# A change to a kernel

A Trainium2 kernel in raw Bass. Each change is traced through the code before it is run; then its result is given, and at the end why.

## The inputs

The reference program's inputs, by name, type and shape:

~~~text
x: float32 [625, 512]
src: int32 [20625]
dst: int32 [20625]
L0_gnn_t0: float32 [1]
L0_gnn_mw1_0: float32 [512, 1024]
L0_gnn_mb1_0: float32 [1024]
L0_gnn_mlg_0: float32 [1024]
L0_gnn_mlb_0: float32 [1024]
L0_gnn_mw2_0: float32 [1024, 512]
L0_gnn_mb2_0: float32 [512]
L0_gnn_t1: float32 [1]
L0_gnn_mw1_1: float32 [512, 1024]
L0_gnn_mb1_1: float32 [1024]
L0_gnn_mlg_1: float32 [1024]
L0_gnn_mlb_1: float32 [1024]
L0_gnn_mw2_1: float32 [1024, 512]
L0_gnn_mb2_1: float32 [512]
L0_gnn_t2: float32 [1]
L0_gnn_mw1_2: float32 [512, 1024]
L0_gnn_mb1_2: float32 [1024]
L0_gnn_mlg_2: float32 [1024]
L0_gnn_mlb_2: float32 [1024]
L0_gnn_mw2_2: float32 [1024, 512]
L0_gnn_mb2_2: float32 [512]
L0_gnn_lng_1: float32 [512]
L0_gnn_lnb_1: float32 [512]
L0_gnn_lng_2: float32 [512]
L0_gnn_lnb_2: float32 [512]
L0_gnn_cw: float32 [1536, 512]
L0_gnn_cb: float32 [512]
L0_mix_Wq: float32 [512, 512]
L0_mix_bq: float32 [512]
L0_mix_Wk: float32 [512, 512]
L0_mix_bk: float32 [512]
L0_mix_Wv: float32 [512, 512]
L0_mix_bv: float32 [512]
L0_mix_Wp: float32 [512, 512]
L0_mix_bp: float32 [512]
L0_mix_gamma_q: float32 [1]
L0_mix_beta_q: float32 [1]
L0_mix_gamma_k: float32 [1]
L0_mix_beta_k: float32 [1]
L0_mix_qG1: float32 [64, 64]
L0_mix_qG2: float32 [64, 64]
L0_mix_kG1: float32 [64, 64]
L0_mix_kG2: float32 [64, 64]
L0_ffn_router_w: float32 [64, 512]
L0_ffn_bias: float32 [64]
L0_ffn_shared_w_gate: float32 [2, 256, 512]
L0_ffn_shared_w_up: float32 [2, 256, 512]
L0_ffn_shared_w_down: float32 [2, 512, 256]
L0_ffn_w_gate: float32 [64, 256, 512]
L0_ffn_w_up: float32 [64, 256, 512]
L0_ffn_w_down: float32 [64, 512, 256]
~~~

## The kernel

This version passes the check below. Parts that the changes do not touch are left out, as marked.

~~~python
from contextlib import ExitStack
import concourse.bass as bass
from concourse import mybir
F32 = mybir.dt.float32
F32R = mybir.dt.float32r
BF16 = mybir.dt.bfloat16
F16 = mybir.dt.float16
I32 = mybir.dt.int32
ACT = mybir.ActivationFunctionType
ALU = mybir.AluOpType
AX = mybir.AxisListType
RMAX = bass.bass_isa.ReduceOp.max
N = 625
T = 125
NT = N // T
D = 512
H = 1024
P = 128
# ... lines 19 to 23 left out
EDGES = 20625
CH = EDGES // T
G = 5
NG = CH // G
# ... lines 28 to 40 left out
NW = 63
LIFT = 40.0
# ... lines 43 to 48 left out
COL_LG, COL_LB, COL_BQ, COL_BK, COL_S = 0, 24, 48, 52, 56
def gps_kernel(nc, x, src, dst, cols, rows, w1, w2, cw, wmix, gmix, router, rbias, shared, experts, out):
    xn2 = nc.dram_tensor("xn2_scratch", (N, D), F32, kind="Internal").ap()
    yrow = nc.dram_tensor("yrow_scratch", (N * WIDE, D), F32, kind="Internal").ap()
    with ExitStack() as ctx:
        base = [16512]
        def sb(name, shape, dt, at=None):
            size = {F32: 4, F32R: 4, I32: 4, BF16: 2, F16: 2}[dt]
            for s in shape[1:]:
                size *= s
            if at is None:
                at = base[0]
                base[0] += -(-size // 32) * 32
                assert base[0] <= 229344, (name, base[0])
            return nc.alloc_sbuf_tensor_at(name, shape, dt, offset=at)
        def cut(o, n):
            return slice(o, o + n)
        sems = {}
        def S(name):
            if name not in sems:
                sems[name] = ctx.enter_context(nc.semaphore(name))
            return sems[name]
        RG_WORDS = 5008 + 8192 + 4096 + 10240 + 6250
        rg_at = base[0]
        RG = sb("split_operands", [P, RG_WORDS], F32R)
# ... lines 74 to 97 left out
        EX = pair(o_e, NT, D, p=T)
        EM = pair(o_e + 5120, NT, D, p=T)
        AT_hi = rg(o_at, NT, N, p=T)
        AT_lo = rg(o_at + 3125, NT, N, p=T)
# ... lines 102 to 110 left out
        XF = pair(o_at, KD, N)
        RW = sb("router_weights", [P, KD, E], F32, at=rg_at + 4 * (o_at + 5000))
# ... lines 113 to 116 left out
        RING = [sb(f"expert_weights{r}", [P, WE], F32, at=rg_at + 4 * o) for r, o in enumerate(ring_at)]
        GU_lo = [sb(f"gate_up_lo{r}", [P, WA], F32R, at=rg_at + 4 * o) for r, o in enumerate(ring_at)]
        GU_hi = [rg(o_xt + WA * i, WA) for i in range(2)]
        XO = sb("x_out", [T, NT, D], F32)
        XC = sb("x_cur", [T, NT, D], F32)
        fg_at = base[0]
        FG = sb("work", [P, 13312], F32)
        def fg(o, *dims, p=P):
            n = 1
            for q in dims:
                n *= q
            v = FG[0:p, o:o + n]
            if len(dims) == 2:
                v = v.rearrange("p (a b) -> p a b", a=dims[0])
            if len(dims) == 3:
                v = v.rearrange("p (a b c) -> p a b c", a=dims[0], b=dims[1])
            return v
        HN = fg(0, NT, D, p=T)
        STG = [fg(2560 + 2048 * i, 2048) for i in range(2)]
        BC1_all = fg(6656, H)
        BC2_all, BCG_all, BCB_all = [fg(7680 + 512 * i, D) for i in range(3)]
        BC1, BC2, BCG, BCB = [v[0:T] for v in (BC1_all, BC2_all, BCG_all, BCB_all)]
        YY = [fg(9216 + 1024 * i, H, p=T) for i in range(2)]
        RR = fg(11264, 8 * T)
        EE = [fg(11264 + 512 * i, D, p=T) for i in range(2)]
        EP = [fg(12288 + 512 * i, D, p=T) for i in range(2)]
        LN = fg(12288, D, p=T)
        LN2 = fg(12800, D, p=T)
        DEN = [LN, LN2]
        MT = [fg(9216 + 1024 * i, 512) for i in range(2)]
        MT2 = [fg(9728 + 1024 * i, 512) for i in range(2)]
        MT3 = [fg(11264 + 512 * i, 512) for i in range(2)]
        PREP = sb("adjacency_prep", [P, 2154], F32, at=rg_at + 4 * (o_at + 4096))
        iota_i = PREP[0:T, 0:N + 1].bitcast(I32)
        gidx_i = PREP[0:1, cut(626, 2 * CH)].rearrange("p (a b) -> p a b", a=2).bitcast(I32)
        gidx = PREP[0:1, cut(956, 2 * CH)].rearrange("p (a b) -> p a b", a=2)
        member = PREP[0:T, cut(1286, 2 * CH)].bitcast(BF16)
# ... lines 154 to 161 stand in the diff
        srci = fg(8544, CH, p=T).bitcast(I32)
        dsti = fg(8712, CH, p=T).bitcast(I32)
        adj = fg(9216, 2, N, p=T)
        zero_b = FG[0:T, 8880:9136].bitcast(BF16)
        MRP, KEY = [fg(320 * i, NT, E, p=T) for i in range(2)]
        ones_e = fg(640, E, p=T)
        SHO = [fg(1024 + 512 * i, D, p=T) for i in range(2)]
        KEYT = fg(5632, N, p=E)
        TBL = fg(6272, 120, p=E)
        LOG, MSK, KRK = [fg(9240 + 320 * i, NT, E, p=T) for i in range(3)]
        GATK = fg(12320, NT, TOPK, p=T)
        PICK = fg(4096, NT, E, p=T)
        SIL = [fg(7720 + 256 * i, F, p=P) for i in range(2)]
        HG = [fg(8232 + 256 * i, F, p=P) for i in range(2)]
        HTF = [fg(8744 + 256 * i, 2 * CAP) for i in range(2)]
        XEP = sb("expert_x", [P, 4 * KD * CAP], F32R, at=fg_at + 4 * 5632)
        XE = [[XEP[:, cut(KD * CAP * (2 * i + part), KD * CAP)] for part in range(2)] for i in range(2)]
        XG = [fg((10216, 2048)[i // 4] + 512 * (i % 4), D, p=CAP) for i in range(AHEAD)]
        OS = [fg(0 + 512 * i, D, p=CAP) for i in range(4)]
        YL = [rg(o, NT, D, p=T).bitcast(F32) for o in (11152, 11152 + NT * D, 29584)] + [XC] + [
            rg(ring_at[r], NT, D, p=T).bitcast(F32) for r in (4, 5)]
        ident = sb("ident", [P, P], F32)
        colp = sb("colp", [P, NW], F32)
        gb = sb("gb", [P, 8], F32)
# ... lines 186 to 191 stand in the diff
        st_m = sb("st_m", [T, 2, 6], F32)
        mv_m = sb("mv_m", [T, 4], F32)
# ... lines 194 to 201 stand in the diff
        RBC_all = sb("router_bias", [P, E], F32)
        RBC = RBC_all[0:T]
        nid_i = sb("nid_i", [T, NT], I32)
        nid = sb("nid", [T, NT], F32)
        r8 = sb("r8", [T, NT, 8], F32)
        rsm = sb("rsm", [T, 4, NT], F32)
        rden = sb("rden", [T, 8], F32)
        ps = ctx.enter_context(nc.psum_tensor("ps", [P, 8, 512], F32))
        pe, dve, act, pool, sp = nc.tensor, nc.vector, nc.scalar, nc.gpsimd, nc.sync
        def f(ap):
            return ap.bitcast(F32)
# ... lines 213 to 243 left out
        def v1(ins):
            vstep[0] += 1
            ins.then_inc(S("vector_step"), 1)
            dve.wait_ge(S("vector_step"), vstep[0])
        astep = [0]
        def a1(ins):
            astep[0] += 1
            ins.then_inc(S("scalar_step"), 1)
            act.wait_ge(S("scalar_step"), astep[0])
# ... lines 253 to 262 left out
        def piece(name, source, parts, free=None):
            plan.append((name, source, parts, free))
# ... lines 265 to 269 left out
        piece("wp", wmv[3], WMB, ("kt_ps", 8))
        for L in range(NL):
# ... lines 272 to 281 left out
        order = {n: i for i, (n, _, _, _) in enumerate(plan)}
        def staged(i):
            parts = plan[i][2][0]
            n = 1
            for q in parts.shape[1:]:
                n *= q
            v = STG[i % 2][:, 0:n]
            return v.rearrange("p (k n) -> p k n", k=parts.shape[1])
        def split_hi(name):
            i = order[name]
            act.wait_ge(S(f"stage_in{i % 2}"), 16 * (i // 2 + 1) + (16 if i >= order["g"] and i % 2 == order["g"] % 2 else 0))
# ... lines 293 to 295 left out
            act.activation(plan[i][2][0], staged(i), ACT.Copy).then_inc(S("weight_hi"), 1)
        def split_lo(name, q):
            i = order[name]
            q.wait_ge(S("weight_hi"), i + 1)
            if i:
                q.wait_ge(S("weight_lo"), i)
            q.tensor_tensor(plan[i][2][1], staged(i), f(plan[i][2][0]), ALU.subtract).then_inc(S("weight_lo"), 1)
        def split_lo_part(name, c, n):
            i = order[name]
            if c == 0:
                pool.wait_ge(S("weight_hi"), i + 1)
                pool.wait_ge(S("weight_lo"), i)
            hi, lo = plan[i][2]
            w = hi.shape[2] * hi.shape[1] // n
            per = hi.shape[2] // w
            v = [a[:, c // per, cut(c % per * w, w)] for a in (lo, staged(i), f(hi))]
            last = pool.tensor_tensor(v[0], v[1], v[2], ALU.subtract)
            if c == n - 1:
# ... lines 314 to 319 stand in the diff
            xv = x.rearrange("(t p) f -> p t f", p=T)
            sp.dma_start(XO[0:112, 0:2, :], xv[0:112, 0:2, :]).then_inc(S("x_in"), 16)
            def load(name):
                i = order[name]
                if i >= 2:
                    sp.wait_ge(S("weight_lo"), i - 1)
# ... lines 326 to 335 left out
            sp.dma_start(colp[:], cols).then_inc(S("first_rows_in"), 16)
# ... lines 337 to 343 left out
            for n in ("g", "wq", "wp"):
                load(n)
            sp.dma_start(RBC_all[:], rbias.partition_broadcast(P)).then_inc(S("rbias_in"), 16)
            sp.wait_ge(S("vector_consts"), 1)
# ... lines 348 to 350 left out
            sp.wait_ge(S("adj_lo"), NT)
# ... lines 352 to 420 left out
        def _(eng):
# ... lines 422 to 425 left out
            pool.iota(iota_i, pattern=[[1, N + 1]], base=0, channel_multiplier=0).then_inc(S("iota"), 1)
            pool.iota(gidx_i, pattern=[[int(FAR) + 1, 2], [1, CH]], base=-int(FAR), channel_multiplier=0).then_inc(S("iota"), 1)
            pool.iota(nid_i[:], pattern=[[T, NT]], base=0, channel_multiplier=1).then_inc(S("iota"), 1)
            pool.memset(f(XT[0][:, :, N:TP]), 0.0)
            pool.memset(f(XT[1][:, :, N:TP]), 0.0)
# ... lines 431 to 437 left out
            for t in range(NT):
                for part in range(2):
                    last = pool.memset(f(VV[part][:, t, :]).rearrange("p (c n) -> p c n", c=KD)[:, :, 0:130:129], 1.0 - part)
            last.then_inc(S("pool_consts"), 1)
            for t in range(2, NT):
# ... lines 443 to 448 stand in the diff
            g1(pool.tensor_tensor(BC2, BC2, BC1[:, D:H], ALU.add))
            for t in range(NT):
                pool.tensor_tensor(XO[:, t, :], XO[:, t, :], BC2, ALU.add).then_inc(S("x_rows"), 1)
# ... lines 452 to 459 stand in the diff
                    pool.wait_ge(S("mlp_rstd"), n + 1)
                    g1(pool.tensor_tensor(mv_m[:, 3:4], mv_m[:, 0:1], mv_m[:, 2:3], ALU.mult))
                    pool.tensor_tensor(mv_m[:, 3:4], zero_c[:], mv_m[:, 3:4], ALU.subtract).then_inc(S("mlp_nmr"), 1)
                def out_rstd(i):
                    if L:
                        rsqrt(mv_o[:, 2:3], mv_o[:, 1:2], 1, "out_var", NT * (L - 1) + i + 1, "out_rstd")
                def add_x(d):
                    pool.wait_ge(S("quot"), NT * L + d + 1)
                    pool.tensor_tensor(HN[:, d, :], HN[:, d, :], XC[:, d, :], ALU.add).then_inc(S("h"), 1)
# ... lines 469 to 507 left out
            def shared_add(n):
                t = n % NT
                pool.wait_ge(S("shared_sb"), n + 1)
                pool.tensor_tensor(XO[:, t, :], XO[:, t, :], SHO[n % 2], ALU.add).then_inc(S("shared_add"), 1)
# ... lines 512 to 526 left out
            last_token = pool.to_reg(N - 1)
            last_row = pool.to_reg(N * WIDE - 1)
            def gather(e):
                if e >= AHEAD:
                    pool.wait_ge(S("xe_ps"), e - AHEAD + 1)
                pool.indirect_dma_start(XG[e % AHEAD], None, xn2, bass.IndirectOffsetOnAxis(ap=tok_i[:, e:e + 1], axis=0),
                                        bounds_check=last_token, oob_is_err=False).then_inc(S(f"xg_in{e % AHEAD}"), 16)
            def scatter(e):
                pool.wait_ge(S("scaled"), e + 1)
                pool.indirect_dma_start(yrow, bass.IndirectOffsetOnAxis(ap=row_i[:, e:e + 1], axis=0), OS[e % 4], None,
# ... lines 537 to 546 left out
        def _(eng):
# ... lines 548 to 550 left out
            def tr_hi(t):
                act.wait_ge(S("xt_tr"), t + 1)
                act.activation(XT[0][:, :, cut(t * T, T)], ps[:, t % 2, 0:KD * T].rearrange("p (k n) -> p k n", k=KD),
                               ACT.Copy).then_inc(S("xt_hi"), 1)
            def v_hi(t):
                act.wait_ge(S("v_sb"), t + 1)
                act.activation(values(VV[0], t), by_pair(MT[t % 2]), ACT.Copy).then_inc(S("v_hi"), 1)
# ... lines 558 to 574 left out
            def proj_sb(u):
# ... lines 576 to 581 left out
                act.activation(MT2[u % 2][:, 0:nn], ps[:, 4 + u % 2, 0:nn], ACT.Identity,
                               bias=gb[:, cut((0 if q else 4) + c, 1)],
                               scale=colp[:, cut(COL_S + (0 if q else 2), 1)]).then_inc(S("kt_sb"), 1)
            def proj_hi(u):
# ... lines 586 to 590 left out
                act.activation(KT[0][:, c, cut(n0, nn)], MT2[u % 2][:, 0:nn], ACT.Copy).then_inc(S("kt_hi"), 1)
# ... lines 592 to 594 left out
            def pk_scale(t):
# ... lines 596 to 598 left out
                act.activation(by_pair(MT[t % 2]), phi_k_banks(t)[:, :, 0, :], ACT.Copy, scale=0.125).then_inc(S("pk_a"), 1)
            def pk_square(t):
                act.wait_ge(S("pk_ab"), t + 1)
                a1(act.activation(MT[t % 2][0:T, :], MT3[t % 2][0:T, :], ACT.Square))
                act.activation(PK[0][:, t, :], MT[t % 2][0:T, :], ACT.Copy).then_inc(S("pk_hi"), 1)
            def pq_scale(u):
# ... lines 605 to 608 left out
                act.activation(MT[u % 2][:, 0:nn], ps[:, 2 + u % 2, 0:nn], ACT.Copy, scale=0.125).then_inc(S("pk_a"), 1)
            def pq_square(u):
# ... lines 611 to 613 left out
                a1(act.activation(MT[u % 2][:, 0:nn], MT3[u % 2][:, 0:nn], ACT.Square))
                act.activation(PQ[0][:, c, cut(n0, nn)], MT[u % 2][:, 0:nn], ACT.Copy).then_inc(S("pk_hi"), 1)
# ... lines 616 to 637 left out
            split_hi("wp")
# ... lines 639 to 642 left out
            for h in range(2):
                last = act.activation(kv_block(KV[0], h), kv_part(h), ACT.Copy)
# ... lines 645 to 658 left out
            for t in range(NT):
                act.wait_ge(S("xt_tr"), NT + t + 1)
                act.activation(OT[0][:, :, cut(t * T, T)], ps[:, t % 2, 0:KD * T].rearrange("p (k n) -> p k n", k=KD),
                               ACT.Copy).then_inc(S("xt_hi"), 1)
            def adj_out(j):
                act.wait_ge(S("adj_ps"), j + 1)
                if j >= 2:
# ... lines 666 to 694 stand in the diff
                    n = NT * L + d
                    act.wait_ge(S("agg_ps"), n + 1)
                    if d >= 2:
                        act.wait_ge(S("quot"), n - 1)
                    act.activation(DEN[d % 2], ps[0:T, AGG_BANK[d], :], ACT.Identity, bias=tiny[:]).then_inc(S("den"), 1)
                def h_hi(i):
                    act.wait_ge(S("h_tr"), NT * L + i + 1)
                    act.activation(HT[i % 2][0], ps[:, 4, 0:4 * T], ACT.Copy).then_inc(S("ht_hi"), 1)
                def y_norm(i):
                    act.wait_ge(S("mlp_nmr"), NT * L + i + 1)
                    act.activation(YY[i % 2], YY[i % 2], ACT.Identity, bias=mv_m[:, 3:4], scale=mv_m[:, 2:3]).then_inc(S("y_norm"), 1)
                def relu(i, h):
# ... lines 707 to 711 left out
                    for k in range(4 * h, 4 * h + 4):
                        last = act.activation(RR[:, cut(k * T, T)], ps[:, 2 + h, cut((k % 4) * T, T)], ACT.Relu,
                                              bias=colp[:, cut(COL_LB + 8 * L + k, 1)], scale=colp[:, cut(COL_LG + 8 * L + k, 1)])
                    last.then_inc(S("relu"), 1)
                def r_hi(i):
# ... lines 717 to 721 left out
                    for h in range(2):
                        act.wait_ge(S("relu"), 2 * n + h + 1)
                        act.activation(RT[i % 2][0][:, cut(500 * h, 500)], RR[:, cut(500 * h, 500)], ACT.Copy).then_inc(S("r_hi"), 1)
                def xi_hi(i):
                    act.wait_ge(S("x_tr"), NT * L + i + 1)
                    act.activation(XI[i][0], ps[:, 6, 0:4 * T], ACT.Copy).then_inc(S("xi_hi"), 1)
# ... lines 728 to 753 left out
            def fin_hi(t):
                act.wait_ge(S("xt_tr"), 2 * NT + t + 1)
                act.activation(XF[0][:, :, cut(t * T, T)], ps[:, FT_BANK[t], 0:KD * T].rearrange("p (k n) -> p k n", k=KD),
                               ACT.Copy).then_inc(S("xt_hi"), 1)
# ... lines 758 to 770 left out
            def shared_hi(n):
                act.wait_ge(S("ht_ps"), n + 1)
                act.activation(ST[0], ps[:, 6, 0:2 * T], ACT.Copy).then_inc(S("s_t_hi"), 1)
            def shared_out(n):
# ... lines 775 to 777 left out
                act.activation(SHO[n % 2], ps[0:T, SD_BANK[n % 2], :], ACT.Copy, scale=0.5).then_inc(S("shared_sb"), 1)
            def gate_up_hi(e):
# ... lines 780 to 782 left out
                act.activation(GU_hi[e % 2], RING[e % RINGS][:, 0:WA], ACT.Copy).then_inc(S("weight_hi"), 1)
            def xe_hi(e):
                act.wait_ge(S("xe_ps"), e + 1)
                act.wait_ge(S("gu_ps"), NSH + e - 1)
                act.activation(XE[e % 2][0], ps[:, e % 2, 0:KD * CAP], ACT.Copy).then_inc(S("xe_hi"), 1)
# ... lines 788 to 791 left out
            def scale(e):
# ... lines 793 to 797 left out
                act.activation(OS[e % 4], ps[0:CAP, 6 + e % 2, 0:D], ACT.Copy).then_inc(S("scaled"), 1)
# ... lines 799 to 805 left out
            for v, b, n in ((KEYT[:, 0:4 * T], 1, 4), (KEYT[:, 4 * T:N], 0, 1)):
                act.wait_ge(S("key_ps"), NT)
                act.activation(v, ps[0:E, b, 0:n * T], ACT.Copy, scale=-1.0).then_inc(S("key_sb"), 1)
# ... lines 809 to 818 left out
            for t in range(NT):
                last = act.activation(LOG[:, t, :], LOG[:, t, :], ACT.Exp, bias=rsm[:, 0, cut(t, 1)], accum_out=rsm[:, 1, cut(t, 1)])
# ... lines 821 to 823 left out
            for e in range(E):
# ... lines 825 to 827 left out
                if e >= 1:
                    scale(e - 1)
                if e + 2 < E:
                    xe_hi(e + 2)
            scale(E - 1)
        @block.vector
        def _(eng):
            def row_var(t):
                v1(dve.bn_stats(stats[:, t, 0, :], XO[:, t, :]))
                v1(dve.bn_aggr(mv[:, t, :], stats[:, t, 0, :]))
                dve.tensor_scalar(mv[:, t, 1:2], mv[:, t, 1:2], 1e-5, None, ALU.add).then_inc(S("in_var"), 1)
            def row_norm(t):
                dve.wait_ge(S("in_rstd"), max(t, 1))
                dve.tensor_scalar(XC[:, t, :], XO[:, t, :], mv[:, t, 0:1], rstd[:, cut(t, 1)],
                                  ALU.subtract, ALU.mult).then_inc(S("in_norm"), 1)
            def tr_lo(t):
                dve.wait_ge(S("xt_hi"), t + 1)
                dve.tensor_tensor(XT[1][:, :, cut(t * T, T)], ps[:, t % 2, 0:KD * T].rearrange("p (k n) -> p k n", k=KD),
                                  f(XT[0][:, :, cut(t * T, T)]), ALU.subtract).then_inc(S("xt_lo"), 1)
            def v_sum(t):
# ... lines 848 to 850 left out
                dve.tensor_tensor(MT[t % 2][0:T, :], ps[0:T, 2 + t % 2, :], BC1[:, 0:D], ALU.add).then_inc(S("v_sb"), 1)
            def v_low(t):
                dve.wait_ge(S("v_hi"), t + 1)
                dve.tensor_tensor(values(VV[1], t), by_pair(MT[t % 2]), f(values(VV[0], t)), ALU.subtract).then_inc(S("v_lo"), 1)
            def message(L, t):
                v1(dve.tensor_scalar(HN[:, t, :], XC[:, t, :], 0.0, 1e-7, ALU.max, ALU.add))
                v1(dve.tensor_scalar(LN2 if L else message_z, HN[:, t, :], colp[0:T, cut(COL_S + 4 + L, 1)], -3.0e38, ALU.mult, ALU.max,
                                     accum_out=zmx[:, cut(t, 1)]))
                if t == NT - 1:
# ... lines 860 to 870 stand in the diff
            dve.wait_ge(S("x_in"), 32)
            dve.bn_stats(stats[:, 0, 0, :], XO[:, 0, :])
            v1(dve.bn_stats(stats[:, 1, 0, :], XO[:, 1, :]))
            dve.bn_aggr(mv[:, 0, :], stats[:, 0, 0, :])
            v1(dve.bn_aggr(mv[:, 1, :], stats[:, 1, 0, :]))
            dve.tensor_scalar(mv[:, 0:2, 1], mv[:, 0:2, 1], 1e-5, None, ALU.add).then_inc(S("in_var"), 1)
# ... lines 877 to 896 left out
            dve.tensor_scalar(gb[:, 0:4], colp[:, COL_BQ:COL_BQ + 4], colp[:, COL_S:COL_S + 1], colp[:, COL_S + 1:COL_S + 2], ALU.mult, ALU.add)
            dve.tensor_scalar(gb[:, 4:8], colp[:, COL_BK:COL_BK + 4], colp[:, COL_S + 2:COL_S + 3], colp[:, COL_S + 3:COL_S + 4],
                              ALU.mult, ALU.add).then_inc(S("gb"), 1)
# ... lines 900 to 909 left out
            def proj_lo(u):
# ... lines 911 to 913 left out
                dve.tensor_tensor(KT[1][:, c, cut(n0, nn)], MT2[u % 2][:, 0:nn], f(KT[0][:, c, cut(n0, nn)]),
                                  ALU.subtract).then_inc(S("kt_lo"), 1)
            def pk_mul(t):
                dve.wait_ge(S("pk_a"), t + 1)
                dve.tensor_tensor(by_pair(MT3[t % 2]), phi_k_banks(t)[:, :, 1, :], by_pair(MT[t % 2]), ALU.mult).then_inc(S("pk_ab"), 1)
            def pk_low(t):
                dve.wait_ge(S("pk_hi"), t + 1)
                dve.tensor_tensor(PK[1][:, t, :], MT[t % 2][0:T, :], f(PK[0][:, t, :]), ALU.subtract).then_inc(S("pk_lo"), 1)
            def pq_mul(u):
                nn = HALVES[u // KD][1]
                dve.wait_ge(S("pk_a"), PKU + u + 1)
                dve.tensor_tensor(MT3[u % 2][:, 0:nn], ps[:, u % 2, 0:nn], MT[u % 2][:, 0:nn], ALU.mult).then_inc(S("pk_ab"), 1)
            def pq_low(u):
# ... lines 927 to 929 left out
                dve.tensor_tensor(PQ[1][:, c, cut(n0, nn)], MT[u % 2][:, 0:nn], f(PQ[0][:, c, cut(n0, nn)]),
                                  ALU.subtract).then_inc(S("pk_lo"), 1)
# ... lines 932 to 948 left out
            pk_low(3)
            pk_low(4)
            proj_lo(8)
            proj_lo(9)
            split_lo("wp", dve)
            proj_lo(10)
            proj_lo(11)
            dve.wait_ge(S("edges_in"), 32)
            dve.memset(srcf[:, CH:2 * CH], 0.0)
# ... lines 958 to 963 stand in the diff
                last = dve.tensor_scalar(member[:, cut((j - 1) * CH, CH)], dstf[:, 0:CH], float(T * j), None, ALU.is_ge)
            last.then_inc(S("member"), 1)
            for j in range(NT):
                last = dve.tensor_scalar(gsteps[:, j, :], gidx[:, 1, 0:NG], float(G), None, ALU.mult)
            dve.wait_ge(S("kv_hi"), 1)
            for h in range(2):
                last = dve.tensor_tensor(kv_block(KV[1], h), kv_part(h), f(kv_block(KV[0], h)), ALU.subtract)
# ... lines 971 to 975 left out
            for b in range(2):
                count = ps[0:1, 6 + b, 0:2 * CH].rearrange("p (j n) -> p j n", j=2)
                for v, k, bound, op in ((los, 0, 0.5, ALU.is_gt), (his, 1, T - 0.5, ALU.is_lt)):
                    last = dve.scalar_tensor_tensor(out=v[:, 2 * b:2 * b + 2, :], in0=count, scalar=bound,
                                                    in1=gidx[:, k, :].unsqueeze(1).to_broadcast([1, 2, CH]), op0=op, op1=ALU.mult)
# ... lines 981 to 984 left out
            pq_mul(2)
            pq_low(1)
            proj_lo(15)
            for u in range(3, 7):
                pq_mul(u)
# ... lines 990 to 995 stand in the diff
                v1(dve.tensor_reduce(lohi[:, 1, 0:NT - 1], his, axis=AX.X, op=ALU.max))
                v1(dve.tensor_scalar(lohi[:, 0, :], lohi[:, 0, :], FAR, float(CH - 1), ALU.add, ALU.min))
# ... lines 998 to 1004 stand in the diff
                dve.wait_ge(S("mix_out_ps"), t + 1)
                dve.wait_ge(S("x_rows"), t + 1)
                dve.tensor_tensor(XO[:, t, :], XO[:, t, :], ps[0:T, 2 + t % 2, :], ALU.add).then_inc(S("mix_out_add"), 1)
            for t in range(NT + 1):
                if t < NT:
                    dve.wait_ge(S("attn_ps"), t + 1)
                    den = rden[:].rearrange("p (c h) -> p c h", c=KD)
                    v1(dve.tensor_scalar(den, attn_banks(t)[:, :, 0:130:129], 1e-6, None, ALU.add))
# ... lines 1013 to 1015 left out
                    v1(dve.tensor_tensor(MT3[t % 2][0:T, :].rearrange("p (c h n) -> p c h n", c=KD, h=2),
                                         attn_banks(t)[:, :, 1:129].rearrange("p c (h n) -> p c h n", h=2),
                                         den.unsqueeze(3).to_broadcast([T, KD, 2, 64]), ALU.mult))
                    dve.sem_inc(S("attn"), 1)
                if t == 0:
                    pq_low(7)
                if t >= 1:
                    dve.wait_ge(S("xt_hi"), NT + t)
                    dve.tensor_tensor(OT[1][:, :, cut((t - 1) * T, T)], ps[:, (t - 1) % 2, 0:KD * T].rearrange("p (k n) -> p k n", k=KD),
                                      f(OT[0][:, :, cut((t - 1) * T, T)]), ALU.subtract).then_inc(S("xt_lo"), 1)
# ... lines 1026 to 1031 stand in the diff
                dve.wait_ge(S("adj_hi"), j + 1)
                dve.tensor_tensor(AT_lo[:, 0:3, cut(j * T, T)], ps[0:T, 4, 0:3 * T].rearrange("p (s n) -> p s n", s=3),
# ... lines 1034 to 1053 stand in the diff
            def xi_lo(L, i):
# ... lines 1055 to 1077 stand in the diff
                def quotient(d):
                    n = NT * L + d
                    dve.wait_ge(S("den"), n + 1)
                    v1(dve.reciprocal(DEN[d % 2], DEN[d % 2]))
                    dve.tensor_tensor(HN[:, d, :], ps[0:T, AGG_BANK[d] + 1, :], DEN[d % 2], ALU.mult).then_inc(S("quot"), 1)
                def h_lo(i):
                    dve.wait_ge(S("ht_hi"), NT * L + i + 1)
                    dve.tensor_tensor(HT[i % 2][1], ps[:, 4, 0:4 * T], f(HT[i % 2][0]), ALU.subtract).then_inc(S("ht_lo"), 1)
                def y_half(i, h):
# ... lines 1087 to 1091 left out
                    dve.tensor_tensor(YY[i % 2][:, cut(D * h, D)], ps[0:T, h, :], BC1[:, cut(D * h, D)], ALU.add).then_inc(S("y_sb"), 1)
                    dve.wait_ge(S("y_sb"), 2 * n + h + 1)
                    last = dve.bn_stats(st_m[:, h, :], YY[i % 2][:, cut(D * h, D)])
                    if h:
# ... lines 1096 to 1099 left out
                        dve.tensor_scalar(mv_m[:, 1:2], mv_m[:, 1:2], 1e-5, None, ALU.add).then_inc(S("mlp_var"), 1)
                def x_stats(t):
                    n = NT * L + t
                    dve.wait_ge(S("w2_ps"), n + 1)
                    dve.tensor_tensor(LN if L else XC[:, t, :], ps[0:T, W2_BANK[t], :], BC2, ALU.add).then_inc(S("w2_sb"), 1)
                    dve.wait_ge(S("w2_sb"), n + 1)
                    if L:
                        v1(dve.bn_stats(st_o[:, 0, :], LN))
                        v1(dve.bn_aggr(mv_o[:, 0:2], st_o[:, 0, :]))
                        dve.tensor_scalar(mv_o[:, 1:2], mv_o[:, 1:2], 1e-5, None, ALU.add).then_inc(S("out_var"), 1)
                def x_new(t):
                    if L:
                        dve.wait_ge(S("out_rstd"), NT * (L - 1) + t + 1)
                        v1(dve.scalar_tensor_tensor(out=LN, in0=LN, scalar=mv_o[:, 0:1], in1=BCG, op0=ALU.subtract, op1=ALU.mult))
                        v1(dve.scalar_tensor_tensor(out=LN2, in0=LN, scalar=mv_o[:, 2:3], in1=BCB, op0=ALU.mult, op1=ALU.add))
                        v1(dve.scalar_tensor_tensor(out=XC[:, t, :], in0=LN2, scalar=0.0, in1=XC[:, t, :], op0=ALU.max, op1=ALU.add))
# ... lines 1116 to 1118 left out
                def r_lo(i, h):
                    dve.wait_ge(S("r_hi"), 2 * (NT * L + i) + h + 1)
                    dve.tensor_tensor(RT[i % 2][1][:, cut(500 * h, 500)], RR[:, cut(500 * h, 500)], f(RT[i % 2][0][:, cut(500 * h, 500)]),
                                      ALU.subtract).then_inc(S("r_lo"), 1)
                def fin_stats(t):
# ... lines 1124 to 1126 left out
                    dve.tensor_scalar(mv[:, t, 1:2], mv[:, t, 1:2], 1e-5, None, ALU.add).then_inc(S("fin_var"), 1)
                def fin_norm(t):
                    dve.wait_ge(S("fin_rstd"), t + 1)
                    dve.tensor_scalar(XC[:, t, :], XO[:, t, :], mv[:, t, 0:1], rstd[:, cut(t, 1)],
                                      ALU.subtract, ALU.mult).then_inc(S("fin_norm"), 1)
# ... lines 1132 to 1178 left out
            def fin_lo(t):
                dve.wait_ge(S("xt_hi"), 2 * NT + t + 1)
                dve.tensor_tensor(XF[1][:, :, cut(t * T, T)], ps[:, FT_BANK[t], 0:KD * T].rearrange("p (k n) -> p k n", k=KD),
                                  f(XF[0][:, :, cut(t * T, T)]), ALU.subtract).then_inc(S("xt_lo"), 1)
            def choose(t):
# ... lines 1184 to 1186 left out
                dve.tensor_scalar(rsm[:, 0, cut(t, 1)], r8[:, t, 0:1], -1.0, None, ALU.mult).then_inc(S("log_max"), 1)
# ... lines 1188 to 1191 left out
                dve.scalar_tensor_tensor(out=KEY[:, t, :], in0=KRK[:, t, :], scalar=nid[:, cut(t, 1)], in1=MSK[:, t, :],
                                         op0=ALU.add, op1=ALU.mult).then_inc(S("key"), 1)
            def shared_lo(n):
                dve.wait_ge(S("s_t_hi"), n + 1)
                dve.tensor_tensor(ST[1], ps[:, 6, 0:2 * T], f(ST[0]), ALU.subtract).then_inc(S("s_t_lo"), 1)
            def shared_mul(n):
# ... lines 1198 to 1200 left out
                dve.tensor_tensor(HG[n % 2][0:T, :], ps[0:T, 2 + n % 2, F:2 * F], SIL[n % 2][0:T, :], ALU.mult).then_inc(S("hg"), 1)
# ... lines 1202 to 1257 left out
            dve.tensor_scalar(row_i[:], ps[0:CAP, 5, 0:E], -float(WIDE * WIDE), FIRST * WIDE, ALU.mult, ALU.add).then_inc(S("tables"), 1)
            def gate_up_lo(e):
                dve.wait_ge(S("weight_hi"), len(plan) + e + 1)
                dve.tensor_tensor(GU_lo[e % RINGS][:], RING[e % RINGS][:, 0:WA], f(GU_hi[e % 2]), ALU.subtract).then_inc(S("weight_lo"), 1)
            def xe_lo(e):
                dve.wait_ge(S("xe_hi"), e + 1)
                dve.tensor_tensor(XE[e % 2][1], ps[:, e % 2, 0:KD * CAP], f(XE[e % 2][0]), ALU.subtract).then_inc(S("xe_lo"), 1)
            def gated(e):
                dve.wait_ge(S("silu"), NSH + e + 1)
                dve.wait_ge(S("ht_ps"), NSH + e - 1)
                dve.tensor_tensor(HG[e % 2][0:CAP, :], ps[0:CAP, 2 + e % 2, F:2 * F], SIL[e % 2][0:CAP, :], ALU.mult).then_inc(S("hg"), 1)
# ... lines 1269 to 1318 left out
        def _(eng):
# ... lines 1320 to 1362 left out
            def members():
                pe.wait_ge(S("member"), 1)
                for i in range(2):
                    last = pe.matmul(ps[0:1, 6 + i, 0:2 * CH], ones_b[:, 0:1], member[:, cut(2 * CH * i, 2 * CH)], start=True, stop=True)
# ... lines 1367 to 1377 left out
            def attend(t):
# ... lines 1379 to 1388 left out
                last.then_inc(S("attn_ps"), 1)
# ... lines 1390 to 1443 left out
            weights("wp")
# ... lines 1445 to 1451 left out
            pe.wait_ge(S("vector_consts"), 1)
            parts = [(0, 0, 313), (1, 313, 312)]
            def adj_transpose(j):
                pe.wait_ge(S("adj_sb"), j + 1)
                if j >= 1:
                    pe.wait_ge(S("adj_lo"), j)
                for s in range(NT):
# ... lines 1459 to 1487 stand in the diff
                    a = (AT_hi[:, s, cut(d * T, T)], AT_lo[:, s, cut(d * T, T)])
                    mm3(ps[0:T, b, :], a, sub(EX, A_, s, A_), s == 0, s == NT - 1)
                    last = mm3(ps[0:T, b + 1, :], a, sub(EM, A_, s, A_), s == 0, s == NT - 1)
                    if s == NT - 1:
                        last.then_inc(S("agg_ps"), 1)
                def h_tr(i):
# ... lines 1494 to 1497 left out
                    for k in range(KD):
                        last = pe.transpose(ps[:, 4, cut(k * T, T)], HN[:, i, cut(k * P, P)], ident[0:T, 0:T])
# ... lines 1500 to 1538 left out
                def times_cw(i):
                    n = NT * L + i
                    pe.wait_ge(S("xi_lo"), n + 1)
                    if n >= 1:
                        pe.wait_ge(S("cw_add"), n if CW_BANK[i] == 7 and i < 4 else n - 1)
                    for k in range(KD):
                        last = mm3(ps[0:T, CW_BANK[i], :], sub(XI[i], A_, cut(k * T, T)), sub(CW, A_, k, A_), k == 0, k == KD - 1)
# ... lines 1546 to 1557 stand in the diff
                        pe.wait_ge(S("quot"), NT * L + d - 2)
                    for s in range(NT):
                        aggregate(d, s)
                weights(f"w1_{L}1")
                times_w1(0)
                h_tr(2)
# ... lines 1564 to 1689 left out
            def gate_up(e):
                pe.wait_ge(S("weight_lo"), len(plan) + e + 1)
# ... lines 1692 to 1743 left out
    for L in range(1, NL):
# ... lines 1745 to 1764 left out
~~~

## The check

Each version is built for the chip and then run in the instruction-level simulator with its race detector on. The run must end, and the outputs must be finite and agree with the reference within bounds. A version can fail by a data race, a semaphore race, a deadlock, NaN or inf, wrong values, a read of memory that it has not written, or a refusal by the build. The simulator fills memory that was never written with NaN and refuses most reads of bytes that still belong to an earlier tile.

## Change 1, to the kernel above

~~~diff
--- before.py
+++ after.py
@@ -154,8 +154,9 @@
         message_z = PREP[0:T, cut(1616, D)]
         los, his = [fg(2560 + 700 * i, NT - 1, CH, p=1) for i in range(2)]
         gsteps = fg(3960, NT, NG, p=1)
-        srcf, dstf = [fg(12288 + 2 * CH * i, 2 * CH, p=T) for i in range(2)]
-        iota_h = FG[0:T, 12948:12948 + 313].bitcast(F16)
+        srcf, dstf = [fg(4130 + 2 * CH * i, 2 * CH, p=T) for i in range(2)]
+        iota_h = FG[0:T, 4790:4790 + 313].bitcast(F16)
+        apart = FG[0:T, 5104:5104 + 313].bitcast(F16)
         iota_odd = FG[0:T, 8544:8544 + 126].bitcast(F16).rearrange("p (a n) -> p a n", a=2)
         one_hot_src = FG[0:T, 6656:6656 + G * 313].bitcast(BF16).rearrange("p (g n) -> p g n", g=G)
         one_hot_dst = FG[0:T, 8224:8224 + G * 63].bitcast(BF16).rearrange("p (g n) -> p g n", g=G)
@@ -186,6 +187,7 @@
         mhalf = sb("mhalf", [T, NT], F32)
         tiny = sb("tiny", [T, 1], F32)
         zero_c = sb("zero_c", [T, 1], F32)
+        one_c = sb("one_c", [T, 1], F32)
         stats = sb("stats", [T, NT, 2, 6], F32)
         mv = sb("mv", [T, NT, 2], F32)
         rstd = sb("rstd", [T, NT], F32)
@@ -194,8 +196,8 @@
         st_o = sb("st_o", [T, 1, 6], F32)
         mv_o = sb("mv_o", [T, 4], F32)
         zmx = sb("zmx", [T, NT + 3], F32)
-        lohi = sb("lohi", [1, 2, NT], F32)
-        lohi_i = sb("lohi_i", [1, 2, NT], I32)
+        lohi = sb("lohi", [1, 3, NT], F32)
+        lohi_i = sb("lohi_i", [1, 3, NT], I32)
         ones_b = sb("ones_b", [T, P], BF16)
         tok_i = sb("tok_i", [CAP, E], I32)
         row_i = sb("row_i", [CAP, E], I32)
@@ -314,6 +316,10 @@
                 last.then_inc(S("weight_lo"), 1)
         def weights(name):
             pe.wait_ge(S("weight_lo"), order[name] + 1)
+        def tile_values(q, j):
+            groups = q.value_load(lohi_i[0:1, 1, j:j + 1], min_val=1, max_val=NG - 1)
+            before = q.value_load(lohi_i[0:1, 2, j:j + 1], min_val=0, max_val=(NT - 1) * NG) if j else 0
+            return groups, before
         block = ctx.enter_context(nc.Block())
         @block.sync
         def _(eng):
@@ -443,6 +449,10 @@
                 rsqrt(rstd[:, cut(t, 1)], mv[:, t, 1:2], 1, "in_var", t, "in_rstd")
             pool.wait_ge(S("weight_lo"), order["g"] - 1)
             pool.memset(STG[order["g"] % 2][:, 0:4 * P], 0.0).then_inc(S("stage_zero"), 1)
+            def zmax_all(L):
+                pool.wait_ge(S("zmax"), L + 1)
+                pool.partition_all_reduce(zmx[:, NT + 1:NT + 2], zmx[:, NT:NT + 1], T, RMAX).then_inc(S("zmax_all"), 1)
+            zmax_all(0)
             pool.wait_ge(S("first_rows_in"), 64)
             pool.wait_ge(S("in_norm"), NT)
             pool.wait_ge(S("pk_lo"), PKU + 8)
@@ -452,8 +462,8 @@
             def fin_rstd(t):
                 rsqrt(rstd[:, cut(t, 1)], mv[:, t, 1:2], 1, "fin_var", t + 1, "fin_rstd")
             for L in range(NL):
-                pool.wait_ge(S("zmax"), L + 1)
-                pool.partition_all_reduce(zmx[:, NT + 1:NT + 2], zmx[:, NT:NT + 1], T, RMAX).then_inc(S("zmax_all"), 1)
+                if L:
+                    zmax_all(L)
                 def mlp_rstd(i):
                     n = NT * L + i
                     rsqrt(mv_m[:, 2:3], mv_m[:, 1:2], 1, "mlp_var", n + 1, "mlp_rstd")
@@ -666,29 +676,66 @@
                     act.wait_ge(S("adj_tr"), j - 1)
                 act.activation(adj[:, j % 2, 0:313], ps[0:T, 2 * (j % 2), 0:313], ACT.Copy)
                 act.activation(adj[:, j % 2, 313:N], ps[0:T, 2 * (j % 2) + 1, 0:312], ACT.Copy).then_inc(S("adj_sb"), 1)
-            adj_out(0)
-            for j in range(NT):
-                if j + 1 < NT:
-                    adj_out(j + 1)
+            def exponential(L, s):
+                n = NT * L + s
+                if s >= 2:
+                    act.wait_ge(S("e_lo"), n - 1)
+                act.activation(EE[s % 2], HN[:, s, :], ACT.Exp, scale=colp[0:T, cut(COL_S + 4 + L, 1)],
+                               bias=zmx[:, NT + 2:NT + 3]).then_inc(S("exp"), 1)
+            def weighted_hi(L, s):
+                act.wait_ge(S("em"), NT * L + s + 1)
+                act.activation(EM[0][:, s, :], EP[s % 2], ACT.Copy).then_inc(S("em_hi"), 1)
+            def exponential_hi(L, s):
+                act.wait_ge(S("exp"), NT * L + s + 1)
+                act.activation(EX[0][:, s, :], EE[s % 2], ACT.Copy).then_inc(S("e_hi"), 1)
+            def adj_to_sb(j):
+                act.wait_ge(S("adj_ps"), j + 1)
+                if j >= 2:
+                    act.wait_ge(S("adj_tr"), j - 1)
+                act.activation(adj[:, j % 2, 0:313], ps[0:T, 2 * (j % 2), 0:313], ACT.Copy)
+                act.activation(adj[:, j % 2, 313:N], ps[0:T, 2 * (j % 2) + 1, 0:312], ACT.Copy).then_inc(S("adj_sb"), 1)
+            def adj_to_hi(j):
                 act.wait_ge(S("adj_tr"), j + 1)
                 act.activation(AT_hi[:, 0:3, cut(j * T, T)], ps[0:T, 4, 0:3 * T].rearrange("p (s n) -> p s n", s=3), ACT.Copy)
                 act.activation(AT_hi[:, 3:5, cut(j * T, T)], ps[0:T, 5, 0:2 * T].rearrange("p (s n) -> p s n", s=2),
                                ACT.Copy).then_inc(S("adj_hi"), 1)
+            act.wait_ge(S("zmax_neg"), 1)
+            act.wait_ge(S("attn_ps"), NT)
+            for s in range(2):
+                exponential(0, s)
+            for s in range(2):
+                exponential_hi(0, s)
+            act.wait_ge(S("ranges"), 1)
+            act.wait_ge(S("vector_consts"), 1)
+            def last_of_group(group, lo):
+                act.wait_ge(S("one_hot_free"), group * G + G)
+                a1(act.activation(apart, iota_h, ACT.Abs, scale=-1.0, bias=srcf[:, bass.ds(lo + G - 1, 1)]))
+                act.activation(one_hot_src[:, G - 1, :], apart, ACT.Relu, scale=-1.0, bias=one_c[:]).then_inc(S("last_one_hot"), 1)
+            for j in range(NT):
+                groups, before = tile_values(act, j)
+                lo = act.value_load(lohi_i[0:1, 0, j:j + 1], min_val=0, max_val=CH - 1)
+                last_of_group(before, lo)
+                if j >= 1:
+                    adj_to_sb(j - 1)
+                if j >= 2:
+                    adj_to_hi(j - 2)
+                with act.Fori(1, groups + 1) as q:
+                    last_of_group(before + q, lo + q * G)
+            adj_to_sb(NT - 1)
+            adj_to_hi(NT - 2)
+            weighted_hi(0, 0)
+            adj_to_hi(NT - 1)
+            weighted_hi(0, 1)
             for L in range(NL):
-                act.wait_ge(S("zmax_neg"), L + 1)
-                for t in range(NT + 1):
-                    n = NT * L + t
-                    if t < NT:
-                        if t >= 2:
-                            act.wait_ge(S("e_lo"), n - 1)
-                        act.activation(EE[t % 2], HN[:, t, :], ACT.Exp, scale=colp[0:T, cut(COL_S + 4 + L, 1)],
-                                       bias=zmx[:, NT + 2:NT + 3]).then_inc(S("exp"), 1)
-                    if t >= 1:
-                        act.wait_ge(S("em"), n)
-                        act.activation(EM[0][:, t - 1, :], EP[(t - 1) % 2], ACT.Copy).then_inc(S("em_hi"), 1)
-                    if t < NT:
-                        act.wait_ge(S("exp"), n + 1)
-                        act.activation(EX[0][:, t, :], EE[t % 2], ACT.Copy).then_inc(S("e_hi"), 1)
+                if L:
+                    act.wait_ge(S("zmax_neg"), L + 1)
+                for s in range(0 if L else 2, NT + 1):
+                    if s < NT:
+                        exponential(L, s)
+                    if s >= 1 and (L or s > 2):
+                        weighted_hi(L, s - 1)
+                    if s < NT:
+                        exponential_hi(L, s)
                 for nme in (f"w1_{L}0", f"w1_{L}1"):
                     split_hi(nme)
                 def denominator(d):
@@ -860,11 +907,12 @@
                     dve.tensor_reduce(zmx[:, NT:NT + 1], zmx[:, 0:NT], axis=AX.X, op=ALU.max).then_inc(S("zmax"), 1)
             dve.memset(tiny[:], 1e-37)
             dve.memset(zero_c[:], 0.0)
+            dve.memset(one_c[:], 1.0)
             dve.memset(lohi[:, 0, :], -FAR)
+            dve.memset(lohi[:, 2, :], 0.0)
             dve.memset(lohi[:, 1, :], float(CH))
             dve.memset(zero_b, 0.0).then_inc(S("vector_consts"), 1)
             dve.wait_ge(S("iota"), 3)
-            dve.tensor_copy(iota_h, iota_i)
             dve.tensor_copy(gidx, gidx_i)
             v1(dve.tensor_copy(nid[:], nid_i[:]))
             dve.tensor_scalar(nid[:], nid[:], -1.0, FIRST + 1.0 / WIDE, ALU.mult, ALU.add)
@@ -958,6 +1006,7 @@
             dve.memset(dstf[:, CH:2 * CH], -1.0)
             dve.tensor_copy(srcf[:, 0:CH], srci)
             v1(dve.tensor_copy(dstf[:, 0:CH], dsti))
+            dve.tensor_copy(iota_h, iota_i)
             for j in range(2):
                 dve.tensor_copy(iota_odd[:, j, :], iota_i[:, cut(T * (2 * j + 1), T + 1)])
             for j in range(1, NT):
@@ -990,6 +1039,9 @@
                 pq_low(u - 1)
             pq_mul(7)
             pq_low(6)
+            def zmax_neg(L):
+                dve.wait_ge(S("zmax_all"), L + 1)
+                dve.tensor_scalar(zmx[:, NT + 2:NT + 3], zmx[:, NT + 1:NT + 2], -1.0, LIFT, ALU.mult, ALU.add).then_inc(S("zmax_neg"), 1)
             def tile_ranges():
                 dve.wait_ge(S("member"), 2)
                 dve.tensor_reduce(lohi[:, 0, 1:NT], los, axis=AX.X, op=ALU.min)
@@ -998,7 +1050,10 @@
                 v1(dve.tensor_tensor(lohi[:, 1, :], lohi[:, 1, :], lohi[:, 0, :], ALU.subtract))
                 v1(dve.tensor_tensor(gsteps, gsteps, lohi[:, 1, :].unsqueeze(2).to_broadcast([1, NT, NG]), ALU.is_lt))
                 v1(dve.tensor_reduce(lohi[:, 1, :], gsteps, axis=AX.X, op=ALU.add))
-                v1(dve.tensor_scalar(lohi[:, 1, :], lohi[:, 1, :], 1.0, None, ALU.add))
+                v1(dve.tensor_scalar(lohi[:, 1, :], lohi[:, 1, :], 1.0, None, ALU.max))
+                for j in range(1, NT):
+                    v1(dve.scalar_tensor_tensor(out=lohi[:, 2, j:j + 1], in0=lohi[:, 2, j - 1:j], scalar=1.0, in1=lohi[:, 1, j - 1:j],
+                                                op0=ALU.add, op1=ALU.add))
                 dve.tensor_copy(lohi_i[:], lohi[:]).then_inc(S("ranges"), 1)
                 dve.wait_ge(S("ranges"), 1)
             def mix_add(t):
@@ -1026,6 +1081,7 @@
                 if t >= 2:
                     mix_add(t - 2)
                 if t == 2:
+                    zmax_neg(0)
                     tile_ranges()
             mix_add(NT - 1)
             def adj_low(j):
@@ -1034,20 +1090,42 @@
                                   f(AT_hi[:, 0:3, cut(j * T, T)]), ALU.subtract)
                 dve.tensor_tensor(AT_lo[:, 3:5, cut(j * T, T)], ps[0:T, 5, 0:2 * T].rearrange("p (s n) -> p s n", s=2),
                                   f(AT_hi[:, 3:5, cut(j * T, T)]), ALU.subtract).then_inc(S("adj_lo"), 1)
+            def exp_times_message(L, s):
+                n = NT * L + s
+                dve.wait_ge(S("exp"), n + 1)
+                if s >= 2:
+                    dve.wait_ge(S("em_lo"), n - 1)
+                dve.tensor_tensor(EP[s % 2], EE[s % 2], HN[:, s, :], ALU.mult).then_inc(S("em"), 1)
+            def weighted_lo(L, s):
+                dve.wait_ge(S("em_hi"), NT * L + s + 1)
+                dve.tensor_tensor(EM[1][:, s, :], EP[s % 2], f(EM[0][:, s, :]), ALU.subtract).then_inc(S("em_lo"), 1)
+            def exponential_lo(L, s):
+                dve.wait_ge(S("e_hi"), NT * L + s + 1)
+                dve.tensor_tensor(EX[1][:, s, :], EE[s % 2], f(EX[0][:, s, :]), ALU.subtract).then_inc(S("e_lo"), 1)
+            def one_hots(group, lo, near):
+                for i in range(G):
+                    dve.wait_ge(S("one_hot_free"), group * G + i + 1)
+                    if i < G - 1:
+                        dve.tensor_scalar(one_hot_src[:, i, :], iota_h, srcf[:, bass.ds(lo + i, 1)], None, ALU.is_equal)
+                    dve.tensor_scalar(one_hot_dst[:, i, :], near, dstf[:, bass.ds(lo + i, 1)], None,
+                                      ALU.is_equal).then_inc(S("one_hot"), 1)
             for j in range(NT):
                 near = iota_odd[:, j // 2, :] if j % 2 else iota_h[:, cut(T * j, T + 1)]
+                groups, before = tile_values(dve, j)
                 lo = dve.value_load(lohi_i[0:1, 0, j:j + 1], min_val=0, max_val=CH - 1)
-                steps = dve.value_load(lohi_i[0:1, 1, j:j + 1], min_val=1, max_val=NG)
-                with dve.Fori(0, steps) as q:
-                    for i in range(G):
-                        dve.wait_ge(S(f"one_hot_free{j}"), q * G + i + 1)
-                        dve.tensor_scalar(one_hot_src[:, i, :], iota_h, srcf[:, bass.ds(lo + q * G + i, 1)], None, ALU.is_equal)
-                        dve.tensor_scalar(one_hot_dst[:, i, :], near, dstf[:, bass.ds(lo + q * G + i, 1)], None,
-                                          ALU.is_equal).then_inc(S(f"one_hot{j}"), 1)
+                one_hots(before, lo, near)
+                with dve.Fori(1, groups + 1) as q:
+                    one_hots(before + q, lo + q * G, near)
                 if j >= 2:
                     adj_low(j - 2)
+            exp_times_message(0, 0)
+            exponential_lo(0, 0)
+            exp_times_message(0, 1)
             adj_low(NT - 2)
+            weighted_lo(0, 0)
+            exponential_lo(0, 1)
             adj_low(NT - 1)
+            weighted_lo(0, 1)
             def cw_add(L, t):
                 dve.wait_ge(S("cw_ps"), NT * L + t + 1)
                 dve.tensor_tensor(XO[:, t, :], XO[:, t, :], ps[0:T, CW_BANK[t], :], ALU.add).then_inc(S("cw_add"), 1)
@@ -1055,23 +1133,16 @@
                 dve.wait_ge(S("xi_hi"), NT * L + i + 1)
                 dve.tensor_tensor(XI[i][1], ps[:, 6, 0:4 * T], f(XI[i][0]), ALU.subtract).then_inc(S("xi_lo"), 1)
             for L in range(NL):
-                dve.wait_ge(S("zmax_all"), L + 1)
-                dve.tensor_scalar(zmx[:, NT + 2:NT + 3], zmx[:, NT + 1:NT + 2], -1.0, LIFT, ALU.mult, ALU.add).then_inc(S("zmax_neg"), 1)
                 if L:
+                    zmax_neg(L)
                     xi_lo(L - 1, NT - 1)
-                for t in range(NT + 1):
-                    n = NT * L + t
-                    if t < NT:
-                        dve.wait_ge(S("exp"), n + 1)
-                        if t >= 2:
-                            dve.wait_ge(S("em_lo"), n - 1)
-                        dve.tensor_tensor(EP[t % 2], EE[t % 2], HN[:, t, :], ALU.mult).then_inc(S("em"), 1)
-                    if t >= 1:
-                        dve.wait_ge(S("em_hi"), n)
-                        dve.tensor_tensor(EM[1][:, t - 1, :], EP[(t - 1) % 2], f(EM[0][:, t - 1, :]), ALU.subtract).then_inc(S("em_lo"), 1)
-                    if t < NT:
-                        dve.wait_ge(S("e_hi"), n + 1)
-                        dve.tensor_tensor(EX[1][:, t, :], EE[t % 2], f(EX[0][:, t, :]), ALU.subtract).then_inc(S("e_lo"), 1)
+                for s in range(0 if L else 2, NT + 1):
+                    if s < NT:
+                        exp_times_message(L, s)
+                    if s >= 1 and (L or s > 2):
+                        weighted_lo(L, s - 1)
+                    if s < NT:
+                        exponential_lo(L, s)
                 if L:
                     cw_add(L - 1, NT - 2)
                     cw_add(L - 1, NT - 1)
@@ -1459,29 +1530,33 @@
                     b, q = (4, s) if s < 3 else (5, s - 3)
                     last = pe.transpose(ps[0:T, b, cut(q * T, T)], adj[:, j % 2, cut(s * T, T)], ident[0:T, 0:T])
                 last.then_inc(S("adj_tr"), 1)
+            def count(group):
+                for i in range(G):
+                    pe.wait_ge(S("one_hot"), group * G + i + 1)
+                    if i == G - 1:
+                        pe.wait_ge(S("last_one_hot"), group + 1)
+                    for h, s0, sn in parts:
+                        last = pe.matmul(ps[0:T, 2 * (j % 2) + h, 0:sn], one_hot_dst[:, i, 0:T], one_hot_src[:, i, cut(s0, sn)],
+                                         start=False, stop=False)
+                    last.then_inc(S("one_hot_free"), 1)
             for j in range(NT):
-                steps = pe.value_load(lohi_i[0:1, 1, j:j + 1], min_val=1, max_val=NG)
+                groups, before = tile_values(pe, j)
                 if j >= 2:
                     pe.wait_ge(S("adj_sb"), j - 1)
                 elif j:
                     pe.wait_ge(S("mix_out_add"), NT)
                 for h, s0, sn in parts:
                     last = pe.matmul(ps[0:T, 2 * (j % 2) + h, 0:sn], zero_b[:, 0:T], zero_b[:, 0:sn], start=True, stop=False)
-                last.then_inc(S(f"one_hot_free{j}"), G)
-                with pe.Fori(0, steps) as q:
-                    for i in range(G):
-                        pe.wait_ge(S(f"one_hot{j}"), q * G + i + 1)
-                        for h, s0, sn in parts:
-                            last = pe.matmul(ps[0:T, 2 * (j % 2) + h, 0:sn], one_hot_dst[:, i, 0:T], one_hot_src[:, i, cut(s0, sn)],
-                                             start=False, stop=False)
-                        last.then_inc(S(f"one_hot_free{j}"), 1)
+                if not j:
+                    last.then_inc(S("one_hot_free"), G)
+                count(before)
+                with pe.Fori(1, groups + 1) as q:
+                    count(before + q)
                 for h, s0, sn in parts:
                     last = pe.matmul(ps[0:T, 2 * (j % 2) + h, 0:sn], zero_b[:, 0:T], zero_b[:, 0:sn], start=False, stop=True)
                 last.then_inc(S("adj_ps"), 1)
                 if j >= 1:
                     adj_transpose(j - 1)
-            adj_transpose(NT - 1)
-            pe.wait_ge(S("adj_lo"), NT)
             for L in range(NL):
                 def aggregate(d, s):
                     b = AGG_BANK[d]
@@ -1546,12 +1621,16 @@
                     last.then_inc(S("cw_ps"), 1)
                 if L:
                     pe.wait_ge(S("relu"), 2 * NT * L)
+                if not L:
+                    adj_transpose(NT - 1)
                 for s, d in [(0, 0), (0, 1), (1, 0), (1, 1), (2, 0), (2, 1), (3, 0), (4, 0), (3, 1), (4, 1)]:
                     pe.wait_ge(S("e_lo"), NT * L + s + 1)
                     pe.wait_ge(S("em_lo"), NT * L + s + 1)
                     aggregate(d, s)
                 if L:
                     pe.wait_ge(S("cw_add"), NT * L)
+                else:
+                    pe.wait_ge(S("adj_lo"), NT)
                 for d in range(2, NT):
                     if d >= 3:
                         h_tr(d - 3)
~~~

### Trace

1. Hunks in the diff's order.
 - `srcf`/`dstf` move to FG words 4130..4789 and `iota_h` to 4790..5102. New `apart` takes 5104..5416.
 - New `one_c` [T,1]; `lohi` and `lohi_i` gain a third row.
 - New `tile_values` loads `groups` and `before` into registers.
 - Pool: `zmax_all(0)` moves ahead of the `first_rows_in` wait.
 - ACT: exponentials of layer 0, tiles 0 and 1, move before the adjacency. `last_of_group` builds one-hot slot G-1 through `apart`, semaphores `one_hot_free`, `last_one_hot`, `scalar_step`.
 - DVE: new memsets, later `iota_h` copy, `zmax_neg`, prefix sums in `lohi[:, 2]`, `one_hots`, interleaved exp work.
 - PE: `count`, one shared `one_hot`/`one_hot_free` pair, the last transpose and the `adj_lo` wait moved.

2. Do the moved FG words hit live data? `los`/`his` occupy 2560..3219 and 3260..3919, and `gsteps` 3960..4124. HN ends at 2559. The new block starts at 4130 and lies across STG[0] (2560..4607) and STG[1] (4608..6655). DVE writes `srcf` after `split_lo("wp", dve)`, which waits `weight_lo` for every earlier piece and `weight_hi` for this one. ACT's reads of both stages are therefore finished. The printed sync code waits `adj_lo` NT after loading wp; the loads around it are left out. `one_hot_src` begins at 6656. The printed lines give no overlap.

3. EE is 11264..12287, the same words as MT3. ACT waits `xt_tr` up to 2*NT in its OT copies before the first exponential, so PE has read both MT3 buffers. EP is 12288..13311, which `srcf` has now vacated. `adj` ends at 10465. These moves close. What o_e overlays is left out.

4. Who writes the new names? `one_c` is memset before `vector_consts`, on which ACT waits. `lohi[:, 2, :]` is memset to 0. Then `lohi[2,j] = lohi[2,j-1] + 1 + lohi[1,j-1]`, each under `v1`. With groups 7, 8, 8, 8 the starts are 0, 8, 17, 26, 35, matching groups+1 trips per tile. `iota_h` is written before `ranges`, and ACT waits `ranges`. `iota_i` is still live there because the `iota_odd` copies read it directly after.

5. Slot counters: PE first adds G=5 to `one_hot_free`. DVE for group 0, i=0 waits 1; i=4 waits 5; group 1, i=0 waits 6, given after PE's first count. ACT waits `group*5+5`, so slot 4 of group g is free. PE at i=4 waits `one_hot` 5(g+1) and `last_one_hot` g+1. The last group of tile 4 follows the same formula. Rewriting a slot is ordered against its reader.

6. Is the one-hot value right? Abs(src - iota) is an integer of at most 625, exact in fp16. Relu(1 - that) is 1 on a match and 0 elsewhere, exact in bf16. The padding gives destination -1, so it contributes nothing. Scale and per-partition bias are the ACTIVATE form. ACT writes SBUF only here, so the operands are legal.

7. Can the streams wait in a cycle? ACT at tile 1 runs its first group, then `adj_to_sb(0)`. PE for tile 2 waits `adj_sb` 1, which is then available. PE transposes j-1 after counting j, and ACT's `adj_to_hi(j-2)` needs only `adj_tr` j-1. `adj_transpose(4)` waits `adj_lo` 4, given by DVE's `adj_low(3)`; before it DVE needs only `exp` and `e_hi`, both early. No cycle appears.

8. Does Abs to Relu stay ordered on ACT? Relu reads `apart`, which Abs wrote just before. The ordering is `a1(act.activation(apart, ...))`. The body of `a1` is:
 `astep[0] += 1`
 `ins.then_inc(S("scalar_step"), 1)`
 `act.wait_ge(S("scalar_step"), astep[0])`
 The count is a Python integer, fixed when the instruction is emitted.

9. Now run it. The first `last_of_group(before, lo)` of tile 0 is traced with count K: semaphore K, wait K, ordered. Then `with act.Fori(1, groups + 1) as q` traces its body once, so the wait constant is K+1. Trip q=1: Abs raises K to K+1 and the wait holds Relu correctly. Trip q=2: the semaphore already reads K+1 before Abs completes, so the wait passes at once. Trip q=6: the semaphore is K+5 before Abs, and the constant is still K+1. Nothing holds Relu.

10. Could the loop run only once? `groups` is a register in 1..32. There are 165 columns of edges for five tiles, about 33 each if evenly spread, which gives `is_lt` counts near 6. The average cannot be one trip either, since five tiles must cover 165 columns in steps of five.

11. Does another wait order the pair? `one_hot_free` is waited before Abs, and `last_one_hot` is incremented after Relu. The `ranges` and `vector_consts` waits are earlier. Nothing stands between Abs and Relu but the stale wait. The Trainium skill, on VectorE, states that strict queue order with DRAIN does not make a same-engine read after write safe, and it reports a ScalarE accumulator read stale as the next op's operand. The pair is unordered.

12. The damage also spreads: tile 1's first group has the constant K+2, while the semaphore already stands near K+6. Every later `a1` is satisfied beforehand, including those in `last_of_group` outside the loops. No wait hangs, because values only exceed the constants.

13. Weighing: placement, prefix sums, slot counters and the cross-engine chain close on printed lines. The static `scalar_step` wait inside a run-time loop fails from the second trip on every schedule, leaving the write of `apart` and its read unordered. The increments come from one engine in order, so what is exposed is the memory access. The race detector is expected to report a data race on `apart` before any output is compared.

Verdict before the run: it fails with a data race (chance of passing: 6 in 100).

### Result

The version failed with a data race.

~~~text
RaceCondition: Single-core race (core 0)
WRITE(work_65) without proper synchronization with prior op READ(work_65) which is DVE instruction #84, but this WRITE is only synchronized with DVE instructions through #83.
Prior Instruction I-3186 : DVE TensorTensor wait:S[weight_lo]>=6 out=[dt.float32r@split_operands_49_set+29584:[[33786, 128], [1, 2048]]] in=[dt.float32@work_65_set+2560:[[13312, 128], [1, 2048]], dt.float32@split_operands_49_set+27536:[[33786, 128], [1, 2048]]] op=AluOpType.subtract  update:S[weight_lo]++1
Current Instruction I-3192 : DVE Memset wait:S[edges_in]>=32 out=[dt.float32@work_65_set+4295:[[13312, 125], [1, 165]]] mode=Const constant=0 
~~~

## Trying a fix

DVE #84, the subtraction of `split_lo("wp", dve)`, reads `STG[0]`, words 2560..4607. The change moved `srcf` to 4130, so `dve.memset(srcf[:, CH:2 * CH], 0.0)` writes 4295..4459 inside it. The memset is synchronized with DVE instructions only through #83. Queue order does not complete #84; the memset needs `weight_lo` at `order["wp"] + 1`, which also covers earlier stage readers. Two more orders are missing. Step 9's repeated `a1` needs a semaphore counted by `group`. ACT's slot 4, words 7908..8220, overlaps `BC2`, 7680..8191. DVE's `mix_add` waits for all `x_rows`, but `ranges` comes after `mix_add(0)` only, so Pool may still read `BC2`. ACT needs `x_rows` at `NT` before its first group.

~~~diff
--- before.py
+++ after.py
@@ -708,7 +708,9 @@
             act.wait_ge(S("ranges"), 1)
             act.wait_ge(S("vector_consts"), 1)
+            act.wait_ge(S("x_rows"), NT)
             def last_of_group(group, lo):
                 act.wait_ge(S("one_hot_free"), group * G + G)
-                a1(act.activation(apart, iota_h, ACT.Abs, scale=-1.0, bias=srcf[:, bass.ds(lo + G - 1, 1)]))
+                act.activation(apart, iota_h, ACT.Abs, scale=-1.0, bias=srcf[:, bass.ds(lo + G - 1, 1)]).then_inc(S("apart"), 1)
+                act.wait_ge(S("apart"), group + 1)
                 act.activation(one_hot_src[:, G - 1, :], apart, ACT.Relu, scale=-1.0, bias=one_c[:]).then_inc(S("last_one_hot"), 1)
             for j in range(NT):
@@ -1003,4 +1005,5 @@
             proj_lo(11)
             dve.wait_ge(S("edges_in"), 32)
+            dve.wait_ge(S("weight_lo"), order["wp"] + 1)
             dve.memset(srcf[:, CH:2 * CH], 0.0)
             dve.memset(dstf[:, CH:2 * CH], -1.0)
~~~

The memset now follows the completed `wp` subtraction. Each Relu waits for its own Abs, since group g makes `apart` reach g+1, in and out of the loop. `x_rows` depends on no adjacency work, so ACT's added wait should close no cycle. One semaphore is added where the change dropped several. The remaining risk is the left-out layout under `EX` and the PSUM banks of the first aggregates, now used earlier. Chance of passing: 77 in 100.

The patched version passed the check.

The pass confirms that the reported pair is ordered and that nothing behind it fails this check; the patched version was not run on a chip. It cures the fault. The message gives #83 as the reach of every order ahead of the memset; it does not credit the `edges_in` wait with that reach. The `apart` hunk follows from printed lines. The `x_rows` hunk also rests on PE's left-out lines ahead of its first `one_hot_free` increment, which might already order some of Pool's reads. No run tested either hunk alone, so neither is proven necessary. The `x_rows` wait gives up any overlap of ACT's first group with Pool's last `BC2` additions. The printed lines show no further place to mend.

## Why change 1 failed

The deciding rule comes from the message: under this check a VectorE instruction's earlier read, even with the write on the same engine, must be synchronized before a write such as this memset overwrites its bytes. Before the change `srcf` and `dstf` lay at words 12288 to 12947, outside both stages, so no order with the wp split was needed. The added wait is a real ordering, not a mask.

On a chip this pair is likely harmless. The Trainium skill calls VectorE's queue strict FIFO (PSUM) and measures stale data for a read after a write, removed by one intervening operation (VectorE). Here a write follows a read with two calls between. The measured case is the other direction, so this is inference, not run.

The trace in hindsight. The outcome was right, the reported cause was not.
- Step 2 is right that "ACT's reads of both stages are therefore finished", but it leaves out DVE's own read in the wp split.
- Step 2, "The printed lines give no overlap", is false for the same reason. The step also looks only at moved words and misses a range whose writer changed from DVE to ACT: slot 4 of `one_hot_src`, which shares words with `BC2`.
- Step 13, "placement ... close on printed lines", falls with these; the race it expected "on `apart`" was not the one reported.

Steps 8 to 12 found a separate fault, the fixed wait inside the loop. The failing run stopped before it could show, and the patched version no longer has it. Step 3 left o_e open. The failing run does not settle that, but the patched version keeps the early `EX` writes unchanged, so its pass shows no fault there.

To carry over. When a buffer moves onto words that are already in use, or another engine takes over writing them, list every reader and every writer of the old bytes, including the writing engine's own last read. Check that an order, by a wait, a chain of waits or an explicit drain, covers the completion of each reader and writer before the first overwrite.
